# A change to a kernel

A Trainium2 kernel in raw Bass. Each change is traced through the code before it is run; then its result is given, and at the end why.

## The inputs

From the reference program:

~~~python
kernel_name = 'mk_xattn_ffn_d1_seqx_r8_ae4e09'
~~~

The reference program's inputs, by name, type and shape:

~~~text
x: float32 [8, 128, 128]
ctx_1024: float32 [8, 128, 128]
L0_xattn_wq: float32 [128, 128]
L0_xattn_bq: float32 [128]
L0_xattn_wk: float32 [128, 128]
L0_xattn_bk: float32 [128]
L0_xattn_wv: float32 [128, 128]
L0_xattn_bv: float32 [128]
L0_xattn_wo: float32 [128, 128]
L0_xattn_bo: float32 [128]
L0_ffn_norm_scale: float32 [128]
L0_ffn_gate_w: float32 [32, 128]
L0_ffn_gate_b: float32 [32]
L0_ffn_w1: float32 [32, 256, 128]
L0_ffn_b1: float32 [32, 256]
L0_ffn_w2: float32 [32, 128, 128]
L0_ffn_b2: float32 [32, 128]
~~~

## The kernel

This version passes the check below. Parts that the changes do not touch are left out, as marked.

~~~python
from contextlib import ExitStack
import numpy as np
import concourse.bass as bass
from concourse import mybir
F32 = mybir.dt.float32
BF16 = mybir.dt.bfloat16
I32 = mybir.dt.int32
U32 = mybir.dt.uint32
ALU = mybir.AluOpType
ACT = mybir.ActivationFunctionType
AX = mybir.AxisListType
P = 128
B = 8
D = 128
H = 16
DK = D // H
G = 4
HP = H // 2
E = 32
K = 4
FF = 128
TOK = B * P
C = 64
UNITS = 64
TILES = 48
PAIRS = TILES // 2
FIRST = E
SINGLES = E // 2
DOUBLE = UNITS - TILES
WB = 8
PE_ROWS = (1, 3, 5, 7)
U = 4
ITEMS = [(0,), (1,)] + [(2 * q, 2 * q + 1) for q in range(1, PAIRS)]
START = 3
BEFORE = [sum(map(len, ITEMS[:i])) for i in range(len(ITEMS) + 1)]
PARTS = ((0, 1), (1, 4), (4, 8))
ROW = D + 4
LIMIT = 7.0
ROUND = 3.0 * 2.0 ** 22
ALPHA = 1.702
EPS = 1e-5
C_ID, C_TRI, C_IOTA, C_BASE, C_CODE, C_P, C_DUMMY = 0, 128, 256, 288, 320, 352, 353
C_PAIR = C_DUMMY + TILES
C_NEXT, C_HALF, C_PART, C_MASK = C_PAIR + 1, C_PAIR + 2, C_PAIR + 3, C_PAIR + 4
C_BQ, C_BK, C_BV, C_END = C_MASK + 4, C_MASK + 8, C_MASK + 9, C_MASK + 11
C_BQF = C_MASK + 10
GH = H // G
SLOTS = 3
SUMMED = B - 3
def sent_back(i):
    return 16 * sum(len(ITEMS[j]) for j in range(i % U, i + 1, U))
def fetched(q):
    return 32 * (q // U + 1) - (16 if q % U == 0 else 0)
# ... lines 54 to 74 left out
def blank_rows():
    r = np.zeros((C, E, ROW), np.float32)
    r[:, :, D] = K * TOK + C * np.arange(E)[None, :] + np.arange(C)[:, None]
    return r
def build(nc, x, ctxT, wqkvT, woT, bo, scale, gateT, gate_b, w12T, b12, blank, consts, out):
    ctx = ExitStack()
    def sb(name, shape, dt=F32):
        return ctx.enter_context(nc.sbuf_tensor(name, shape, dt))
    def sem(name):
        return ctx.enter_context(nc.semaphore(name))
    with ctx:
        routed = nc.dram_tensor("routed", (E * TOK, ROW), F32, kind="Internal").ap()
        returned = nc.dram_tensor("returned", (K * TOK + C * E + TILES * P, D), F32, kind="Internal").ap()
# ... lines 88 to 98 left out
        cst = sb("cst", [P, C_END])
# ... lines 100 to 107 left out
        sel = sb("sel", [P, GH, P], BF16)
        id_bf = sb("id_bf", [P, P], BF16)
# ... lines 110 to 113 left out
        ident = cst[:, C_ID:C_ID + P]
# ... lines 115 to 125 left out
        mx = sb("mx", [P, G, 32], BF16)
        mx_words = mx[:, :, :].bitcast(F32)
        mx_parts = mx[:, :, :].rearrange("p g (c two) -> p g c two", two=2)
        mT_sb = sb("mT_sb", [P, P], BF16)
        pT = sb("pT", [P, 2, 2, HP // 2, P])
# ... lines 131 to 168 left out
        plan = sb("plan", [UNITS, 4])
        ecol = sb("ecol", [UNITS, 1])
        e_hot = sb("e_hot", [UNITS, E])
        junk = sb("junk", [UNITS, 2, E])
        base_i = sb("base_i", [UNITS, 1])
        cnt_i = sb("cnt_i", [UNITS, 1])
        a_i = sb("a_i", [UNITS, 1])
        m_i = sb("m_i", [UNITS, 1])
        r0_i = sb("r0_i", [UNITS, 1])
        diag = sb("diag", [UNITS, 4, UNITS])
        tab = sb("tab", [1, 2, UNITS], I32)
        inv = sb("inv", [P, 3, TILES])
        aside = sb("aside", [P, TILES])
        xt = sb("xt", [P, TILES, ROW])
        xtT = sb("xtT", [P, 2, 2, P])
        glu = sb("glu", [P, 2, 2, FF])
        lin = sb("lin", [P, 2, 2, FF])
        sg = sb("sg", [P, 2, 2, FF])
        gs = sb("gs", [P, 2, 2, FF])
        hid = sb("hid", [P, 2, 2, FF])
        hidT = sb("hidT", [P, 2, 2, P])
        dest_all = sb("dest_all", [P, TILES], U32)
        fin = w12_sb[:, :, :].rearrange("p e c -> p (e c)")[:, 0:B * K * D].rearrange("p (b k d) -> p b k d", b=B, k=K)
        acc = y_all
        y_slots = [pT[:, i // 2, 1, 2 * (i % 2):2 * (i % 2) + 2, :] for i in range(U)]
        scores = [ctx.enter_context(nc.psum_tensor(f"scores{i}", [P, 1024], F32)) for i in range(2)]
        bank = [scores[0][:, 0:512], scores[0][:, 512:1024], scores[1][:, 0:512], scores[1][:, 512:1024]]
        bank += [ctx.enter_context(nc.psum_tensor(f"bank{i}", [P, 512], F32))[:, :] for i in range(4, 8)]
        mT_ps = [bank[4][:, 0:P], bank[6][:, 0:P]]
        v_ps = bank[7][:, 0:2 * D].rearrange("p (r d) -> p r d", r=2)
        onT_ps = bank[6][:, P:2 * P]
        wo_ps = bank[5][:, P:P + D]
        tT_ps = bank[5][:, 2 * P:3 * P]
        g_ps = bank[5][:, 3 * P:3 * P + E]
        rank_ps = bank[6][:, 2 * P:2 * P + E]
        bo_ps = bank[5][:, 0:P]
        tT_late = bank[1][:, 0:P]
        g_late = bank[0][:, 0:E]
        cst_ld = sem("cst_ld")
        qa_mm = sem("qa_mm")
        qb_mm = sem("qb_mm")
        kT_mm = sem("kT_mm")
        v_mm = sem("v_mm")
        qa_done = sem("qa_done")
        qb_done = sem("qb_done")
        kT_done = sem("kT_done")
        max_done = [sem("max_done0"), sem("max_done1")]
        split_done = [sem("split_done0"), sem("split_done1")]
        bo_mm = sem("bo_mm")
        bo_done = sem("bo_done")
        mT_mm = [sem("mT_mm0"), sem("mT_mm1")]
        mT_done = [sem("mT_done0"), sem("mT_done1")]
        rows_done = sem("rows_done")
        wqkv_ld = sem("wqkv_ld")
        ln_ld = sem("ln_ld")
        wo_ld = sem("wo_ld")
        ffw_ld = sem("ffw_ld")
        bias_ld = sem("bias_ld")
        filled = sem("filled")
        const_set = sem("const_set")
        pool_set = sem("pool_set")
        st1_done = sem("st1_done")
# ... lines 231 to 253 left out
        on_done = sem("on_done")
        onT_mm = sem("onT_mm")
        onT_done = sem("onT_done")
        wo_mm = sem("wo_mm")
        x2_done = sem("x2_done")
# ... lines 259 to 319 left out
        def counts_of(e):
            return m_bf[:, max(e - SUMMED, 0), :]
        def table(engine, kind, row, start, count, top):
            _, vals = nc.values_load_multi_w_load_instructions(
                tab[0:1, row, bass.ds(start, count)], engines=(kind,), min_val=0, max_val=top,
                skip_runtime_bounds_check_because="the plan clamps the expert to E-1 and the row to the expert's")
            return list(vals)
        def load_starts(engine, j):
            starts = routed.rearrange("(e r) c -> r e c", e=E)[0:C]
            if j >= 2:
                engine.wait_ge(xs_ld[j % 2], 16 * (j // 2))
            engine.dma_start(xt[C:P, 4 * j:4 * j + 4, :], starts[:, 4 * j:4 * j + 4, :]).then_inc(xs_ld[j % 2], 16)
        def load_kept(engine, b):
            src = returned[0:K * TOK, :].rearrange("(b p k) d -> b p k d", k=K, p=P)
            engine.dma_start(fin[:, b, :, :], src[b]).then_inc(fin_ld[b], 16)
        def store_out(engine, b):
            engine.wait_ge(acc_done[b], K)
            engine.dma_start(out[b * P:(b + 1) * P, :], acc[:, b, :]).then_inc(out_st, 16)
        def weighted_sum(engine, bs):
            engine.wait_ge(w_done, 1)
            engine.wait_ge(xr_done, B)
            for k in range(K):
                for b in bs:
                    if k:
                        engine.wait_ge(acc_done[b], k)
                    else:
                        engine.wait_ge(fin_ld[b], 16)
                    engine.scalar_tensor_tensor(out=acc[:, b, :], in0=fin[:, b, k, :], scalar=w_all[:, b, k:k + 1],
                                                in1=acc[:, b, :] if k else xr[:, b, :],
                                                op0=ALU.mult, op1=ALU.add).then_inc(acc_done[b], 1)
        @block.sync
        def _(sp):
# ... lines 352 to 402 left out
        def _(pool):
            pool.memset(half_neg[:, :], -0.5).then_inc(pool_set, 1)
            pool.memset(v_ext[:, :, :, :], 0.0).then_inc(pool_set, 1)
            pool.memset(mx[:, :, :], 0.0).then_inc(pool_set, 1)
            pool.memset(rows[:, :, :, D:ROW], 0.0).then_inc(pool_set, 1)
            pool.memset(bias_tab[:, :], 0.0).then_inc(btab_set, 1)
# ... lines 409 to 411 left out
            def root_one(i):
                lo, hi = PARTS[i]
                pool.wait_ge(ve1_done, i + 1)
                pool.tensor_tensor(rs1[:, lo:hi], ve1[:, lo:hi], half_neg[:, 0:hi - lo], ALU.pow).then_inc(rs1_done, 1)
            def add_bo(lo, hi):
                pool.wait_ge(bo_done, 1)
                for b in range(lo, hi):
                    pool.tensor_tensor(xbo[:, b, :], x_sb[:, b, :], bo_full[:, :], ALU.add).then_inc(xbo_done, 1)
            root_one(0)
            root_one(1)
            pool.wait_ge(cst_ld, 16)
            pool.tensor_scalar(m_sum[:, :], cst[:, C_BASE:C_BASE + E], 1.0 / P, None, ALU.mult).then_inc(msum_done, 1)
            pool.tensor_scalar(less_base[:, :], cst[:, C_BASE:C_BASE + E], -1.0 / P, None, ALU.mult).then_inc(msum_done, 1)
            pool.tensor_scalar(oh_first[:, :], cst[:, C_IOTA:C_IOTA + E], cst[:, C_PART:C_PART + 1], None,
                               ALU.is_equal).then_inc(btab_set, 1)
            for i in range(3):
                pool.wait_ge(x_ld[i], 16)
# ... lines 429 to 436 left out
            def split_again():
                pool.wait_ge(s_mm[0], 4)
                pool.wait_ge(btab_part, 2)
                pool.wait_ge(bres_done, 1)
                pool.tensor_tensor(b_res[0:E, 1, :], b_res[0:E, 0, :], bias_tab[0:E, :], ALU.subtract).then_inc(bres_done, 1)
            def scatter(r, ks):
                pool.wait_ge(rows_done, r + 1)
                pool.wait_ge(pos_done, r + 1)
                pool.wait_ge(filled, 16)
                pool.sem_inc(pool_turn, 1)
                for k in ks:
                    pool.indirect_dma_start(
                        out=routed, out_offset=bass.IndirectOffsetOnAxis(ap=pos[:, r % SLOTS, k:k + 1], axis=0),
                        in_=rows[:, r % SLOTS, k, :], in_offset=None).then_inc(sent[r % SLOTS], 16)
            def root(c):
                if c >= 1:
                    pool.wait_ge(rows_done, c)
                    pool.wait_ge(g_done, c)
                if c < B - 2:
                    pool.wait_ge(mv2_done, c + 1)
                    pool.tensor_scalar(ve2[:, :], mv2[:, 1:2], 1.0 + EPS, EPS * EPS, ALU.mult,
                                       ALU.add).then_inc(ve2_done, 1)
                pool.wait_ge(ve2_done, c + 1)
                pool.tensor_tensor(rs2[:, :], ve2[:, :], half_neg[:, 0:1], ALU.pow).then_inc(rs2_done, 1)
            def write_codes(r):
                if r >= SLOTS:
                    pool.wait_ge(sent[r % SLOTS], 16 * K * (r // SLOTS))
                pool.sem_inc(pool_turn, 1)
                pool.tensor_copy(rows[:, r % SLOTS, :, D], cst[:, C_CODE + K * r:C_CODE + K * (r + 1)]).then_inc(code_set, 1)
            def add_counts(r):
                pool.wait_ge(rank_mm, r + 1)
                pool.tensor_tensor(m_sum[:, :], m_sum[:, :], counts_of(r), ALU.add).then_inc(msum_done, 1)
                pool.wait_ge(code_set, r + 1)
# ... lines 470 to 502 left out
        def _(act):
            act.dma_start(wqkv_sb[:, :], wqkvT).then_inc(wqkv_ld, 16)
            act.dma_start(cst[:, :], consts).then_inc(cst_ld, 16)
            ctx_rows = ctxT.rearrange("i (b t) -> i b t", b=B)
            act.dma_start(cT_all[:, 1:4, :], ctx_rows[:, 1:4]).then_inc(c_ld[1], 16)
            act.dma_start(bo_sb[:, :], bo.to_broadcast([P, D])).then_inc(ln_ld, 16)
            act.dma_start(sc_sb[:, :], scale.to_broadcast([P, D])).then_inc(ln_ld, 16)
            act.dma_start(gb_sb[:, :], gate_b.to_broadcast([P, E])).then_inc(ln_ld, 16)
            def copy(dst, src):
                return act.activation(dst, src, ACT.Copy)
            def by_row(src):
                return src.rearrange("p (b s) -> p b s", s=P)
            def take_y(i, src):
                lo, hi = PARTS[i]
                act.wait_ge(yT_mm, i + 1)
                copy(yT_all[:, lo:hi, :], by_row(src)).then_inc(yT_done, 1)
            def take_q(src):
                act.wait_ge(qa_mm, 1)
                for j in range(GH // 2):
                    act.activation(qm[:, 4:8, j, :], by_row(src), ACT.Identity, bias=cst[:, C_BQ + j:C_BQ + j + 1],
                                   scale=cst[:, C_MASK + j:C_MASK + j + 1]).then_inc(qa_done, 1)
            def take_k(i, src):
                lo, hi = PARTS[i]
                act.wait_ge(kT_mm, i + 1)
                act.activation(kT_sb[:, lo:hi, :], by_row(src), ACT.Identity,
                               bias=cst[:, C_BK:C_BK + 1]).then_inc(kT_done, 1)
            def take_v(r):
                act.wait_ge(v_mm, max(r + 1, 2))
                copy(v_ext[:, r % 2, :, 0:DK], v_ps[:, r % 2, :].rearrange("p (h d) -> p h d", h=H)).then_inc(v_done, 1)
            def round_bias(i):
                n = (3 - i) * E
                if i == 0:
                    act.wait_ge(bias_ld, 16)
                    act.wait_ge(btab_set, 1)
                else:
                    act.wait_ge(bres_done, i)
                src = b_res[0:n, i - 1, :] if i else b_sb[:, :]
                copy(bias_tab[0:n, :], src).then_inc(btab_part, 1)
            def exp_half(half, r):
                act.wait_ge(st_mm[half], r + 1)
                act.activation(pT[:, half, :, :, :], scores[half][:, :].rearrange("p (j i s) -> p j i s", j=2, i=HP // 2),
                               ACT.Exp, scale=float(DK) ** -0.5).then_inc(exp_done[half], 1)
            take_y(0, bank[0][:, 0:P])
            act.wait_ge(cst_ld, 16)
            take_k(0, bank[4][:, 0:P])
            def take_x2(c):
                act.wait_ge(tmp_done, c + 1)
                copy(x2[:, c, :], wo_ps).then_inc(x2_done, 1)
            def write_rows(c):
                if c >= SLOTS:
                    act.wait_ge(sent[c % SLOTS], 16 * K * (c // SLOTS))
                act.wait_ge(rs2_done, c + 1)
                act.activation(rows[:, c % SLOTS, :, 0:D], tmp[:, None, :].to_broadcast([P, K, D]), ACT.Copy,
                               scale=rs2[:, 0:1]).then_inc(rows_done, 1)
            def take_on(c):
                act.wait_ge(onT_mm, c + 1)
                copy(onT[:, :], onT_ps).then_inc(onT_done, 1)
            def take_o(b):
                act.wait_ge(pv_mm, b + 1)
                copy(oT[:, :, :], bank[7]).then_inc(oT_done, 1)
            def take_t(c, src):
                act.wait_ge(tT_mm, c + 1)
                copy(tT[:, :], src).then_inc(tT_done, 1)
            for s in range(B):
# ... lines 567 to 571 left out
                if b >= 0:
                    exp_half(1, b)
                act.wait_ge(mT_mm[0], a + 1)
                copy(mT_sb[0:64, :], mT_ps[0][0:64, :]).then_inc(mT_done[0], 1)
                if s == 0:
                    take_k(1, bank[6][:, P:4 * P])
# ... lines 578 to 588 left out
                if c >= 1:
                    take_t(c, tT_ps)
                act.wait_ge(mT_mm[1], a + 1)
                copy(mT_sb[64:128, :], mT_ps[1][64:128, :]).then_inc(mT_done[1], 1)
                if s == 0:
                    take_k(2, bank[7])
# ... lines 595 to 622 left out
            def take_rows(i):
                act.wait_ge(xtT_mm, i + 1)
                n = len(ITEMS[i])
                copy(xtT[:, i % 2, 0:n, :], bank[4 + i % 2][:, 0:n * P].rearrange("p (h s) -> p h s", h=n)).then_inc(xtT_done, 1)
# ... lines 627 to 647 left out
            def fetch(u):
                if u % 4 == 0:
                    second.extend(table(act, mybir.EngineType.Activation, 0, TILES + u, 4, E - 1))
                act.dma_start(wb[:, u // 2, u % 2, :], w12T[:, bass.ds(second[u], 1), :]).then_inc(wb_ld[u // 4], 16)
            def spread_weights(j):
                if j == 0:
                    act.wait_ge(w_done, 1)
                for m in (2 * j, 2 * j + 1):
                    r, k = m // K, m % K
                    act.activation(diag_w[:, r, k, :], ident, ACT.Copy,
                                   scale=w_all[:, PE_ROWS[r], k:k + 1]).then_inc(diag_w_done, 1)
# ... lines 659 to 677 left out
        def _(pe):
            def busy(k, b=7):
                for _ in range(k):
                    pe.matmul(bank[b], ones_bf[:, :], ones_bf[:, None, :].to_broadcast([P, 4, P]), start=True, stop=True)
            pe.wait_ge(const_set, 1)
            busy(9)
            def turn_y(i, dst):
                lo, hi = PARTS[i]
                pe.wait_ge(y_done, hi)
                for b in range(lo, hi):
                    ins = pe.transpose(dst[:, (b - lo) * P:(b - lo + 1) * P], y_all[:, b, :], ident)
                ins.then_inc(yT_mm, 1)
            def project_k(i, dst):
                lo, hi = PARTS[i]
                pe.wait_ge(c_ld[i], 16)
                pe.matmul(dst, wqkv_sb[:, D:2 * D], cT_all[:, lo:hi, :], start=True, stop=True).then_inc(kT_mm, 1)
            def project_q(i, dst):
                lo, hi = PARTS[i]
                pe.wait_ge(yT_done, i + 1)
                return pe.matmul(dst, wqkv_sb[:, 0:D], yT_all[:, lo:hi, :], start=True, stop=True)
            def project_v(r):
                pe.matmul(v_ps[:, r % 2, :], cT_all[:, r, :], wqkv_sb[:, 2 * D:3 * D], start=True, stop=True).then_inc(v_mm, 1)
            def group(g):
                return slice(32 * g, 32 * g + 32)
            def plain(g, r, j):
                return pe.matmul(bank[g][:, j * P:(j + 1) * P], qm[group(g), r, j, :], kT_sb[group(g), r, :],
                                 start=True, stop=True)
            def shift(g, j):
                pe.matmul(bank[g][:, j * P:(j + 1) * P], sel[group(g), j, :], mT_sb[group(g), :], start=True, stop=False)
            def shifted(g, r, j):
                return pe.matmul(bank[g][:, j * P:(j + 1) * P], kT_sb[group(g), r, :], qm[group(g), r, j, :],
                                 start=False, stop=True)
            def scores_block(half, row_plain, row_shifted):
                mine, other = (2 * half, 2 * half + 1), (2 - 2 * half, 3 - 2 * half)
                def shifts(j):
                    if row_shifted is not None:
                        for g in other:
                            shift(g, j)
                def products(j):
                    if row_shifted is not None:
                        for g in other:
                            ins = shifted(g, row_shifted, j)
                        if j == GH - 1:
                            ins.then_inc(st_mm[1 - half], 1)
                def plains(j):
                    if row_plain is not None:
                        for g in mine:
                            ins = plain(g, row_plain, j)
                        if j == GH - 1:
                            ins.then_inc(s_mm[half], 1)
                shifts(0)
                products(0)
                shifts(1)
                plains(0)
                plains(1)
                products(1)
                plains(2)
                shifts(2)
                plains(3)
                products(2)
                shifts(3)
                products(3)
            def weigh_values(half, par):
                for g in range(2):
                    for j in range(GH):
                        ins = pe.matmul(bank[7][32 * j:32 * j + 32, (2 * half + g) * P:(2 * half + g + 1) * P],
                                        v_ext[:, par, GH * (2 * half + g) + j, :], pT[:, half, g, j, :], start=True, stop=True)
                return ins
            def turn_max(half, r):
                pe.wait_ge(split_done[half], r + 1)
                pe.matmul(mT_ps[half][64 * half:64 * half + 64, :], mx[:, 2 * half:2 * half + 2, :], id_bf[:, :],
                          start=True, stop=True).then_inc(mT_mm[half], 1)
            def turn_on(c):
                pe.wait_ge(on_done, c + 1)
                pe.transpose(onT_ps, on[:, :], ident).then_inc(onT_mm, 1)
            def project_o(c):
                pe.wait_ge(xbo_done, c + 1)
                pe.matmul(wo_ps, ident, xbo[:, c, :], start=True, stop=False)
                pe.wait_ge(onT_done, c + 1)
                pe.matmul(wo_ps, onT[:, :], wo_sb[:, :], start=False, stop=True).then_inc(wo_mm, 1)
            def rank(e):
                pe.wait_ge(m_done, e + 1)
                pe.wait_ge(msum_done, min(e, SUMMED) + 2)
                pe.matmul(rank_ps, tri_bf[:, :], counts_of(e), start=True, stop=False)
                for late in range(SUMMED, e):
                    pe.matmul(rank_ps, ones_bf[:, :], counts_of(late), start=False, stop=False)
                pe.matmul(rank_ps, ones_bf[:, :], m_sum[:, :], start=False, stop=True).then_inc(rank_mm, 1)
            def turn_o(b):
                pe.wait_ge(oT_done, b + 1)
                for g in range(G):
                    ins = pe.transpose(bank[4][:, g * P:(g + 1) * P], oT[:, g, :], ident)
                ins.then_inc(o_mm, 1)
            def turn_t(c, dst):
                pe.wait_ge(tmp_done, c + 1)
                pe.transpose(dst, tmp[:, :], ident).then_inc(tT_mm, 1)
            def gate(c, dst):
                pe.wait_ge(tT_done, c + 1)
                pe.matmul(dst, tT[:, :], gate_sb[:, :], start=True, stop=True).then_inc(gate_mm, 1)
            pe.wait_ge(wqkv_ld, 16)
            project_k(0, bank[4][:, 0:P])
            pe.wait_ge(cst_ld, 16)
            turn_y(0, bank[0])
            busy(1)
            project_q(0, bank[2][:, 0:P]).then_inc(qb_mm, 1)
            busy(2)
            for s in range(B):
                a, b, c, e = s, s - 1, s - 2, s - 3
                if s == 0:
                    pe.wait_ge(kT_done, 1)
                    pe.wait_ge(qb_done, 1)
                if s == 1:
                    pe.wait_ge(kT_done, 2)
                    pe.wait_ge(qb_done, 4)
                if s == 4:
                    pe.wait_ge(qa_done, 2)
                    pe.wait_ge(qb_done, 8)
                if b >= 0:
                    pe.wait_ge(exp_done[0], b + 1)
                    pe.wait_ge(mT_done[1], b + 1)
                scores_block(0, a, b if b >= 0 else None)
                if s == 0:
                    scores_block(1, 0, None)
                    turn_y(1, bank[5])
                    project_k(1, bank[6][:, P:4 * P])
                    project_v(0)
                    project_v(1)
                    pe.wait_ge(const_set, 4)
                    turn_max(0, 0)
                    project_q(1, bank[5][:, 0:3 * P]).then_inc(qb_mm, 1)
                if s == 1:
                    pe.wait_ge(const_set, 5)
                    pe.wait_ge(wo_ld, 32)
                    pe.matmul(bo_ps, cst[:, C_BV:C_BV + 1].to_broadcast([P, P]), wo_sb[:, :],
                              start=True, stop=True).then_inc(bo_mm, 1)
                    pe.wait_ge(kT_done, 3)
                if c >= 0:
                    turn_on(c)
                if b >= 0:
                    if b >= 1:
                        pe.wait_ge(oT_done, b)
                    pe.wait_ge(v_done, b + 2 if b + 2 < B else B)
                    weigh_values(0, b % 2)
                if c >= 0:
                    if c >= 1:
                        pe.wait_ge(g_done, c)
                        project_o(c)
                if s >= 1:
                    turn_max(0, a)
                if b >= 0:
                    pe.wait_ge(exp_done[1], b + 1)
                    weigh_values(1, b % 2).then_inc(pv_mm, 1)
                if e >= 0:
                    rank(e)
                pe.wait_ge(mT_done[0], a + 1)
                scores_block(1, a if s else None, a)
                if s == 0:
                    pe.wait_ge(kT_done, 2)
                    turn_max(1, 0)
                    pe.wait_ge(v_done, 2)
                    project_k(2, bank[7])
                else:
                    if s == 1:
                        pe.wait_ge(bo_done, 1)
                        turn_y(2, bank[5])
                    if c == 0:
                        pe.wait_ge(qa_done, 2)
                        pe.wait_ge(qb_done, 8)
                        project_o(0)
                    turn_o(b)
                    if a < B - 1:
                        project_v(a + 1)
                    if c >= 1:
                        pe.wait_ge(x2_done, c + 1)
                        turn_t(c, tT_ps)
                    if e >= 0:
                        pe.wait_ge(plhot_done, e + 1)
                    turn_max(1, a)
                    if s == 1:
                        project_q(2, bank[5]).then_inc(qa_mm, 1)
                    if c == 0:
                        pe.wait_ge(x2_done, 1)
                        turn_t(c, tT_ps)
                    if c >= 0:
                        gate(c, g_ps)
            pe.wait_ge(exp_done[0], B)
            pe.wait_ge(mT_done[1], B)
            turn_on(B - 2)
            scores_block(0, None, B - 1)
            pe.wait_ge(onT_done, B - 1)
            rank(B - 3)
            pe.wait_ge(g_done, B - 2)
            project_o(B - 2)
            pe.wait_ge(oT_done, B - 1)
            weigh_values(0, (B - 1) % 2)
            pe.wait_ge(exp_done[1], B)
            weigh_values(1, (B - 1) % 2).then_inc(pv_mm, 1)
            turn_t(B - 2, tT_late)
            busy(1, 3)
            turn_o(B - 1)
            gate(B - 2, g_late)
            busy(2, 3)
            pe.wait_ge(plhot_done, B - 2)
            turn_on(B - 1)
            pe.wait_ge(x2_done, B - 1)
            busy(2, 3)
            project_o(B - 1)
            rank(B - 2)
            busy(3, 3)
            turn_t(B - 1, tT_late)
            busy(2, 3)
            pe.wait_ge(g_done, B - 1)
            gate(B - 1, g_late)
            busy(5, 3)
            pe.wait_ge(plhot_done, B - 1)
            rank(B - 1)
            pe.matmul(bank[7][0:UNITS, 0:E], ones_bf[:, 0:UNITS], m_sum[:, :], start=True, stop=False)
            for late in range(SUMMED, B):
                pe.matmul(bank[7][0:UNITS, 0:E], ones_bf[:, 0:UNITS], counts_of(late), start=False, stop=False)
            pe.matmul(bank[7][0:UNITS, 0:E], ones_bf[:, 0:UNITS], less_base[:, :], start=False, stop=True).then_inc(cnt_mm, 1)
            pe.wait_ge(plan_step, 2)
            busy(9)
            pe.wait_ge(diag_done, 1)
            pe.wait_ge(plhot_done, B)
            pe.matmul(bank[6][:, 0:4 * UNITS], ones_f[0:UNITS, :], diag[:, :, :], start=True, stop=True).then_inc(plan_mm, 1)
            def turn_rows(i):
                q = ITEMS[i][0] // 2
                if i == 0:
                    pe.wait_ge(first_ld, 16)
                else:
                    pe.wait_ge(xa_ld[q % U], fetched(q))
                if q >= SINGLES:
                    pe.wait_ge(xb_ld[(q - SINGLES) % 2], 32 * ((q - SINGLES) // 2 + 1))
                else:
                    pe.wait_ge(xs_ld[q // 2 % 2], 16 * (q // 4 + 1))
                for h, t in enumerate(ITEMS[i]):
                    ins = pe.transpose(bank[4 + i % 2][:, h * P:(h + 1) * P], xt[:, t, 0:D], ident)
                ins.then_inc(xtT_mm, 1)
            def bias(dst, t, cols):
                q, h = t // 2, t % 2
                u = TILES + 2 * (q - SINGLES) + h
                hot_b = oh_unit[:, u:u + 1] if q >= SINGLES else oh_first[:, t:t + 1]
                pe.matmul(dst[0:C, :], oh_unit[:, t:t + 1].to_broadcast([P, C]), bias_tab[:, cols], start=True, stop=False)
                pe.matmul(dst[C:P, :], hot_b.to_broadcast([P, C]), bias_tab[:, cols], start=True, stop=False)
            def product(dst, t, src, cols):
                q, h = t // 2, t % 2
                w_b = wb[:, q - SINGLES, h, cols] if q >= SINGLES else w12_sb[:, t, cols]
                pe.matmul(dst[0:C, :], src[:, 0:C], w12_sb[:, bass.ds(first_of[t], 1), cols], start=False, stop=True)
                return pe.matmul(dst[C:P, :], src[:, C:P], w_b, start=False, stop=True)
            def pstep(i):
                par = i % 2
# ... lines 928 to 945 left out
                if i >= 1:
# ... lines 947 to 955 left out
                    for h in range(len(ITEMS[i - 1])):
                        pe.transpose(bank[6 + h][:, 0:P], hid[:, 1 - par, h, :], ident).then_inc(hidT_mm, 1)
                    if START <= i < len(ITEMS) - 1:
                        pe.wait_ge(xtT_done, i)
                        turn_rows(i + 1)
                    for h, t in enumerate(ITEMS[i - 1]):
                        if h:
                            bias(sums[h], t, slice(2 * FF, 2 * FF + D))
                        pe.wait_ge(hidT_done, BEFORE[i - 1] + h + 1)
                        ins = product(sums[h], t, hidT[:, 1 - par, h, :], slice(2 * FF, 2 * FF + D))
                    ins.then_inc(y_mm, 1)
            pe.wait_ge(ffw_ld, 16 * B)
# ... lines 968 to 986 left out
            for i, b in enumerate(PE_ROWS):
                pe.matmul(bank[i][:, 0:D], ident, xr[:, b, :], start=True, stop=False)
            busy(24)
            for i, b in enumerate(PE_ROWS):
                pe.wait_ge(fin_ld[b], 16)
                for k in range(K):
                    ins = pe.matmul(bank[i][:, 0:D], diag_w[:, i, k, :], fin[:, b, k, :], start=False, stop=k == K - 1)
                ins.then_inc(weighed_mm, 1)
        @block.vector
        def _(dve):
            dve.memset(ones_bf[:, :], 1.0).then_inc(const_set, 1)
            dve.memset(ones_f[:, :], 1.0).then_inc(const_set, 1)
            def stats(lo, hi):
                for b in range(lo, hi):
                    dve.bn_stats(st1[:, b, :], x_sb[:, b, :]).then_inc(st1_done, 1)
            def variance(lo, hi):
                for b in range(lo, hi):
                    dve.wait_ge(st1_done, b + 1)
                    dve.bn_aggr(mv1[:, b, :], st1[:, b, :]).then_inc(mv1_done, 1)
                dve.wait_ge(mv1_done, hi)
                dve.tensor_scalar(ve1[:, lo:hi], mv1[:, lo:hi, 1], EPS, None, ALU.add).then_inc(ve1_done, 1)
            def normalise(i):
                dve.wait_ge(rs1_done, i + 1)
                for b in range(*PARTS[i]):
                    dve.tensor_scalar(y_all[:, b, :], x_sb[:, b, :], mv1[:, b, 0:1], rs1[:, b:b + 1],
                                      ALU.subtract, ALU.mult).then_inc(y_done, 1)
            def take_q(r, src, js):
                shape = [P, js.stop - js.start, P]
                dve.scalar_tensor_tensor(out=qm[:, r, js, :], in0=src[:, None, :].to_broadcast(shape),
                                         scalar=cst[:, C_BQF:C_BQF + 1],
                                         in1=cst[:, C_MASK + js.start:C_MASK + js.stop, None].to_broadcast(shape),
                                         op0=ALU.add, op1=ALU.mult).then_inc(qb_done, 1)
            dve.wait_ge(x_ld[0], 16)
            stats(0, 1)
            variance(0, 1)
            normalise(0)
            dve.wait_ge(x_ld[1], 16)
            stats(1, 4)
            variance(1, 4)
            dve.wait_ge(cst_ld, 16)
            dve.wait_ge(qb_mm, 1)
            take_q(0, bank[2][:, 0:P], slice(0, GH))
            normalise(1)
            dve.tensor_copy(id_bf[:, :], ident).then_inc(const_set, 1)
            dve.tensor_scalar(sel[:, :, :], cst[:, C_IOTA:C_IOTA + GH, None].to_broadcast([P, GH, P]),
                              cst[:, C_PAIR:C_PAIR + 1], -1.0, ALU.is_equal, ALU.mult).then_inc(const_set, 1)
            def row_max(half, r):
                mine = slice(2 * half, 2 * half + 2)
                dve.wait_ge(s_mm[half], r + 1)
                if r >= 1:
                    dve.wait_ge(mT_mm[half], r)
                dve.tensor_reduce(mx_words[:, mine, 0:GH], scores[half][:, :].rearrange("p (g j t) -> p g j t", g=2, j=GH),
                                  AX.X, ALU.max).then_inc(max_done[half], 1)
                dve.wait_ge(max_done[half], r + 1)
                dve.tensor_tensor(mx_parts[:, mine, 0:GH, 0], mx_words[:, mine, 0:GH], mx_parts[:, mine, 0:GH, 1],
                                  ALU.subtract).then_inc(split_done[half], 1)
            def row_counts(e):
                dve.wait_ge(hot_done, e + 1)
                if e <= SUMMED:
                    dve.wait_ge(msum_done, e + 2)
                with nc.allow_low_precision(reason="sums of at most four zeros and ones are exact"):
                    dve.tensor_reduce(counts_of(e), hot[:, :, :].rearrange("p k e -> p e k"), AX.X,
                                      ALU.add).then_inc(m_done, 1)
            def row_stats(c):
                dve.wait_ge(wo_mm, c + 1)
                dve.bn_stats(st2[:, :], wo_ps).then_inc(st2_done, 1)
                dve.wait_ge(st2_done, c + 1)
                if c >= 1:
                    dve.wait_ge(ve2_done, c)
                dve.bn_aggr(mv2[:, :], st2[:, :]).then_inc(mv2_done, 1)
                if c >= B - 2:
                    dve.wait_ge(mv2_done, c + 1)
                    dve.wait_ge(rs2_done, c)
                    dve.tensor_scalar(ve2[:, :], mv2[:, 1:2], 1.0 + EPS, EPS * EPS, ALU.mult, ALU.add).then_inc(ve2_done, 1)
            def row_scaled(c):
                dve.wait_ge(mv2_done, c + 1)
                if c >= 1:
                    dve.wait_ge(tT_mm, c)
                    dve.wait_ge(rows_done, c)
                dve.scalar_tensor_tensor(out=tmp[:, :], in0=wo_ps, scalar=mv2[:, 0:1],
                                         in1=sc_sb[:, :], op0=ALU.subtract, op1=ALU.mult).then_inc(tmp_done, 1)
            def row_places(e):
                dve.wait_ge(rank_mm, e + 1)
                dve.tensor_tensor(pl_hot[:, :, :], hot[:, :, :], rank_ps[:, None, :].to_broadcast([P, K, E]),
                                  ALU.mult).then_inc(plhot_done, 1)
                dve.wait_ge(plhot_done, e + 1)
                if e >= SLOTS:
                    dve.wait_ge(sent[e % SLOTS], 16 * K * (e // SLOTS))
                with nc.allow_low_precision(reason="row numbers below 2**15 are exact"):
                    dve.tensor_reduce(pos[:, e % SLOTS, :], pl_hot[:, :, :], AX.X, ALU.add).then_inc(pos_done, 1)
            def row_values(b):
                o16 = bank[4].rearrange("p (h d) -> p h d", h=H)
                dve.wait_ge(o_mm, b + 1)
                dve.reciprocal(rden[:, :, :], o16[:, :, DK:DK + 1]).then_inc(rden_done, 1)
                dve.wait_ge(rden_done, b + 1)
                if b >= 1:
                    dve.wait_ge(onT_mm, b)
                dve.tensor_tensor(on[:, :].rearrange("p (h d) -> p h d", h=H), o16[:, :, 0:DK],
                                  rden[:, :, :].to_broadcast([P, H, DK]), ALU.mult).then_inc(on_done, 1)
            def row_choice(c, src):
                dve.wait_ge(gate_mm, c + 1)
                dve.wait_ge(rs2_done, c + 1)
                dve.scalar_tensor_tensor(out=g_sb[:, :], in0=src, scalar=rs2[:, 0:1], in1=gb_sb[:, :],
                                         op0=ALU.mult, op1=ALU.add).then_inc(g_done, 1)
                dve.wait_ge(g_done, c + 1)
                dve.sem_inc(dve_turn, 1)
                dve.max(top[:, c, :], g_sb[:, :]).then_inc(top_done, 1)
                dve.wait_ge(top_done, c + 1)
                dve.max_index(topi[:, :], top[:, c, :], g_sb[:, :]).then_inc(topi_done, 1)
                dve.wait_ge(topi_done, c + 1)
                dve.tensor_tensor(hot[:, :, :], cst[:, None, C_IOTA:C_IOTA + E].to_broadcast([P, K, E]),
                                  topi[:, 0:K, None].to_broadcast([P, K, E]), ALU.is_equal).then_inc(hot_done, 1)
            dve.wait_ge(pool_set, 4)
            for s in range(B):
                a, b, c, e = s, s - 1, s - 2, s - 3
                row_max(0, a)
                if s == 1:
                    dve.wait_ge(bo_mm, 1)
                    dve.wait_ge(ln_ld, 48)
                    dve.tensor_tensor(bo_full[:, :], bo_ps, bo_sb[:, :], ALU.add).then_inc(bo_done, 1)
                    normalise(2)
                if s == 2:
                    dve.wait_ge(qa_done, 2)
                    for r in range(4, 8):
                        take_q(r, bank[5][:, (r - 4) * P:(r - 3) * P], slice(GH // 2, GH))
                if e >= 0:
                    row_counts(e)
                if c >= 1:
                    row_stats(c)
                    row_scaled(c)
                if e >= 0:
                    row_places(e)
                row_max(1, a)
                if c == 0:
                    row_stats(c)
                    row_scaled(c)
                if s == 0:
                    dve.wait_ge(qb_mm, 2)
                    for r in range(1, 4):
                        take_q(r, bank[5][:, (r - 1) * P:r * P], slice(0, GH))
                    dve.wait_ge(x_ld[2], 16)
                    stats(4, 8)
                    variance(4, 8)
                    dve.tensor_copy(tri_bf[:, :], cst[:, C_TRI:C_TRI + P]).then_inc(const_set, 1)
                    dve.memset(ones_e[:, :], 1.0).then_inc(const_set, 1)
                if b >= 0:
                    row_values(b)
# ... lines 1134 to 1147 left out
            row_places(B - 1)
            dve.tensor_tensor(ew[:, :, :], top[:, :, 0:K], top[:, :, 0:1].to_broadcast([P, B, K]),
                              ALU.subtract).then_inc(wsub_done, 1)
            dve.wait_ge(cnt_mm, 1)
            dve.tensor_scalar(share[:, :], bank[7][0:UNITS, 0:E], 1.0 / C, 0.5 / C - 0.5 - 1.0 / C, ALU.mult,
                              ALU.add).then_inc(plan_step, 1)
            dve.tensor_copy(cnt[:, :], bank[7][0:UNITS, 0:E]).then_inc(plan_step, 1)
# ... lines 1155 to 1158 left out
            dve.wait_ge(plan_step, 4)
            dve.tensor_tensor_scan(incl[:, :], ones_e[:, :], nt[:, :], 0.0, ALU.mult, ALU.add).then_inc(plan_step, 1)
            dve.wait_ge(plan_step, 5)
            dve.tensor_tensor(excl[:, :], incl[:, :], nt[:, :], ALU.subtract).then_inc(plan_step, 1)
            dve.tensor_scalar(past[:, :], incl[:, :], cst[0:UNITS, C_P:C_P + 1], None, ALU.is_le).then_inc(plan_step, 1)
            dve.wait_ge(plan_step, 7)
            dve.tensor_reduce(ecol[:, :], past[:, :], AX.X, ALU.add).then_inc(plan_step, 1)
            dve.wait_ge(plan_step, 8)
            dve.tensor_scalar(plan[:, 0:1], ecol[:, :], float(E - 1), None, ALU.min).then_inc(plan_step, 1)
            dve.wait_ge(plan_step, 9)
            dve.tensor_scalar(e_hot[:, :], cst[0:UNITS, C_IOTA:C_IOTA + E], plan[:, 0:1], None,
                              ALU.is_equal).then_inc(plan_step, 1)
            dve.wait_ge(plan_step, 10)
            dve.tensor_tensor_reduce(out=junk[:, 0, :], in0=e_hot[:, :], in1=excl[:, :], scale=1.0, scalar=0.0,
                                     op0=ALU.mult, op1=ALU.add, accum_out=base_i[:, :]).then_inc(plan_step, 1)
            dve.tensor_tensor_reduce(out=junk[:, 1, :], in0=e_hot[:, :], in1=cnt[:, :], scale=1.0, scalar=0.0,
                                     op0=ALU.mult, op1=ALU.add, accum_out=cnt_i[:, :]).then_inc(plan_step, 1)
            dve.wait_ge(plan_step, 12)
            dve.tensor_scalar(a_i[:, :], base_i[:, :], cst[0:UNITS, C_NEXT:C_NEXT + 1], -float(C), ALU.subtract,
                              ALU.mult).then_inc(plan_step, 1)
            dve.tensor_scalar(m_i[:, :], cnt_i[:, :], -float(C), 0.0, ALU.add, ALU.max).then_inc(plan_step, 1)
            dve.wait_ge(plan_step, 14)
            dve.tensor_tensor(r0_i[:, :], a_i[:, :], m_i[:, :], ALU.min).then_inc(plan_step, 1)
            dve.wait_ge(plan_step, 15)
            dve.scalar_tensor_tensor(out=plan[:, 1:2], in0=plan[:, 0:1], scalar=float(TOK), in1=r0_i[:, :],
                                     op0=ALU.mult, op1=ALU.add).then_inc(plan_step, 1)
            dve.tensor_tensor(plan[:, 2:3], a_i[:, :], r0_i[:, :], ALU.subtract).then_inc(plan_step, 1)
            dve.tensor_tensor(plan[:, 3:4], cnt_i[:, :], r0_i[:, :], ALU.subtract).then_inc(plan_step, 1)
            dve.wait_ge(plan_step, 18)
            dve.tensor_tensor(diag[:, :, :], cst[0:UNITS, None, C_ID:C_ID + UNITS].to_broadcast([UNITS, 4, UNITS]),
                              plan[:, :, None].to_broadcast([UNITS, 4, UNITS]), ALU.mult).then_inc(diag_done, 1)
            dve.wait_ge(plan_mm, 1)
            tab_flat = tab[:, :, :].rearrange("p a i -> p (a i)")
            known = UNITS + FIRST
            dve.tensor_copy(tab_flat[:, 0:known], bank[6][0:1, 0:known]).then_inc(tab_done, 1)
            dve.tensor_scalar(oh_unit[:, :], bank[6][:, 0:UNITS], cst[:, C_PART:C_PART + 1], None,
                              ALU.is_equal).then_inc(inv_done, 1)
            fours = tab_flat[:, known:2 * UNITS].rearrange("p (d i) -> p d i", i=4)
            for a in range(2):
# ... lines 1198 to 1200 left out
            for part, units in ((slice(0, C), slice(0, TILES)), (slice(C, P), slice(TILES, UNITS))):
                low, high = (bank[6][part, a * UNITS:(a + 1) * UNITS][:, units] for a in (2, 3))
                n = units.stop - units.start
                dve.tensor_scalar(inv[part, 0, 0:n], low, cst[part, C_HALF:C_HALF + 1], None, ALU.is_gt).then_inc(inv_done, 1)
                dve.tensor_scalar(inv[part, 1, 0:n], high, cst[part, C_HALF:C_HALF + 1], None,
                                  ALU.is_le).then_inc(inv_done, 1)
# ... lines 1207 to 1211 left out
            dve.wait_ge(btab_set, 3)
            dve.tensor_tensor(aside[0:C, :], inv[0:C, 2, :], cst[0:C, C_DUMMY:C_DUMMY + TILES], ALU.mult).then_inc(aside_done, 1)
            dve.tensor_tensor(aside[C:P, FIRST:TILES], inv[C:P, 2, 0:DOUBLE], cst[C:P, C_DUMMY + FIRST:C_DUMMY + TILES],
                              ALU.mult).then_inc(aside_done, 1)
            dve.wait_ge(aside_done, 2)
            dve.wait_ge(x2_done, B)
# ... lines 1218 to 1229 left out
            dve.tensor_tensor(w_all[:, :, :], ew[:, :, :], rsw[:, :, None].to_broadcast([P, B, K]),
                              ALU.mult).then_inc(w_done, 1)
            def pstep(i):
                par, n, t = i % 2, len(ITEMS[i]), ITEMS[i][0]
# ... lines 1234 to 1240 left out
                dve.wait_ge(sg_done, i + 1)
                dve.tensor_tensor(gs[mine], glu[mine], sg[mine], ALU.mult).then_inc(gs_done, 1)
                dve.wait_ge(gs_done, i + 1)
                if i >= 2:
                    dve.wait_ge(hidT_mm, BEFORE[i - 1])
                dve.scalar_tensor_tensor(out=hid[mine], in0=lin[mine], scalar=1.0, in1=gs[mine],
                                         op0=ALU.add, op1=ALU.mult).then_inc(hid_done, 1)
            def residual(b):
                if b == 0:
                    dve.wait_ge(rs3_done, 1)
                    dve.tensor_scalar(a3[:, :], rs3[:, :], 1.0, None, ALU.add).then_inc(a3_done, 1)
                    dve.tensor_tensor(c3[:, :], mv3[:, :, 0], rs3[:, :], ALU.mult).then_inc(a3_done, 1)
                    dve.wait_ge(a3_done, 2)
                dve.tensor_scalar(xr[:, b, :], x2[:, b, :], a3[:, b:b + 1], c3[:, b:b + 1],
                                  ALU.mult, ALU.subtract).then_inc(xr_done, 1)
            for i in range(len(ITEMS)):
                pstep(i)
# ... lines 1258 to 1262 left out
def kernel(x, ctx_1024, L0_xattn_wq, L0_xattn_bq, L0_xattn_wk, L0_xattn_bk, L0_xattn_wv, L0_xattn_bv,
# ... lines 1264 to 1270 left out
    arrays = {
# ... lines 1272 to 1279 left out
        "b12": np.tile(np.concatenate([b1, b2], axis=1), (3, 1)),
# ... lines 1281 to 1285 left out
    args = {k: nc.dram_tensor(f"in_{k}", v.shape, mybir.dt.from_np(v.dtype), kind="ExternalInput").ap()
            for k, v in arrays.items()}
    out = nc.dram_tensor("out_0", (TOK, D), F32, kind="ExternalOutput").ap()
# ... lines 1289 to 1292 left out
~~~

## The check

Each version is built for the chip and then run in the instruction-level simulator with its race detector on. The run must end, and the outputs must be finite and agree with the reference within bounds. A version can fail by a data race, a semaphore race, a deadlock, NaN or inf, wrong values, a read of memory that it has not written, or a refusal by the build. The simulator fills memory that was never written with NaN and refuses most reads of bytes that still belong to an earlier tile.

## Change 1, to the kernel above

~~~diff
--- before.py
+++ after.py
@@ -745,8 +745,11 @@
                 return ins
             def turn_max(half, r):
                 pe.wait_ge(split_done[half], r + 1)
-                pe.matmul(mT_ps[half][64 * half:64 * half + 64, :], mx[:, 2 * half:2 * half + 2, :], id_bf[:, :],
-                          start=True, stop=True).then_inc(mT_mm[half], 1)
+                if r == 0:
+                    pe.matmul(mT_ps[half][64 * half:64 * half + 64, :], mx[:, 2 * half:2 * half + 2, :], id_bf[:, :],
+                              start=True, stop=True).then_inc(mT_mm[half], 1)
+                else:
+                    pe.matmul(mT_ps[half], mx[:, :, :], id_bf[:, :], start=True, stop=True).then_inc(mT_mm[half], 1)
             def turn_on(c):
                 pe.wait_ge(on_done, c + 1)
                 pe.transpose(onT_ps, on[:, :], ident).then_inc(onT_mm, 1)
@@ -810,8 +813,6 @@
                     pe.matmul(bo_ps, cst[:, C_BV:C_BV + 1].to_broadcast([P, P]), wo_sb[:, :],
                               start=True, stop=True).then_inc(bo_mm, 1)
                     pe.wait_ge(kT_done, 3)
-                if c >= 0:
-                    turn_on(c)
                 if b >= 0:
                     if b >= 1:
                         pe.wait_ge(oT_done, b)
@@ -859,9 +860,9 @@
                         turn_t(c, tT_ps)
                     if c >= 0:
                         gate(c, g_ps)
+                    turn_on(b)
             pe.wait_ge(exp_done[0], B)
             pe.wait_ge(mT_done[1], B)
-            turn_on(B - 2)
             scores_block(0, None, B - 1)
             pe.wait_ge(onT_done, B - 1)
             rank(B - 3)
@@ -1020,16 +1021,15 @@
             stats(0, 1)
             variance(0, 1)
             normalise(0)
+            dve.wait_ge(cst_ld, 16)
+            dve.tensor_copy(id_bf[:, :], ident).then_inc(const_set, 1)
+            dve.tensor_scalar(sel[:, :, :], cst[:, C_IOTA:C_IOTA + GH, None].to_broadcast([P, GH, P]),
+                              cst[:, C_PAIR:C_PAIR + 1], -1.0, ALU.is_equal, ALU.mult).then_inc(const_set, 1)
+            dve.wait_ge(qb_mm, 1)
+            take_q(0, bank[2][:, 0:P], slice(0, GH))
             dve.wait_ge(x_ld[1], 16)
             stats(1, 4)
             variance(1, 4)
-            dve.wait_ge(cst_ld, 16)
-            dve.wait_ge(qb_mm, 1)
-            take_q(0, bank[2][:, 0:P], slice(0, GH))
-            normalise(1)
-            dve.tensor_copy(id_bf[:, :], ident).then_inc(const_set, 1)
-            dve.tensor_scalar(sel[:, :, :], cst[:, C_IOTA:C_IOTA + GH, None].to_broadcast([P, GH, P]),
-                              cst[:, C_PAIR:C_PAIR + 1], -1.0, ALU.is_equal, ALU.mult).then_inc(const_set, 1)
             def row_max(half, r):
                 mine = slice(2 * half, 2 * half + 2)
                 dve.wait_ge(s_mm[half], r + 1)
@@ -1100,6 +1100,8 @@
             for s in range(B):
                 a, b, c, e = s, s - 1, s - 2, s - 3
                 row_max(0, a)
+                if s == 0:
+                    normalise(1)
                 if s == 1:
                     dve.wait_ge(bo_mm, 1)
                     dve.wait_ge(ln_ld, 48)
~~~

### Trace

1. Hunks in order.
 - `turn_max`: for r >= 1 the stationary operand becomes all of `mx` and the output all 128 partitions of `mT_ps[half]` (bank 4 or bank 6, columns 0:128). r = 0 keeps the half form.
 - PE loop: `turn_on(c)` leaves the middle of step s.
 - PE loop end: `turn_on(b)` is added in the `else` branch (s >= 1), after `gate`. It writes `onT_ps = bank[6][:, P:2 * P]`. The later `turn_on(B - 2)` goes.
 - DVE prologue: `id_bf` and `sel` move before `take_q(0)`, `take_q(0)` moves before `stats(1, 4)`, and `normalise(1)` leaves.
 - DVE loop: `normalise(1)` runs at s == 0 after `row_max(0, 0)`.

2. Shapes of the new matmul. `mx` is [P, 4, 32], so there are 128 stationary columns. The moving operand `id_bf` is [P, 128] and the output is [128, 128] fp32, 512 bytes inside one bank. `start=True, stop=True` accumulates nothing. ACT still copies only `mT_ps[0][0:64]` and `mT_ps[1][64:128]`, whose values come from the same columns as before. The operands are legal.

3. Does `turn_max(0, r)` read groups 2 and 3 of `mx` while DVE writes them? `row_max(1, r)` waits for `s_mm[1]` >= r + 1. For r >= 1 that count comes from `scores_block(1, a, a)`, which PE issues after `turn_max(0, a)`; the Trainium skill says matmuls start and complete in program order. The previous write, `row_max(1, r - 1)`, is covered because PE already waited `split_done[1]` >= r in `turn_max(1, r - 1)`. At r = 0 `scores_block(1, 0, None)` comes earlier, and there the old half-width form stays. Closed.

4. Does `turn_max(1, r)` read groups 0 and 1 under a write? `row_max(0, r + 1)` waits `s_mm[0]` >= r + 2, from the next step's `scores_block(0, ...)`, after `turn_max(1, r)`. `row_max(0, r)` was waited for in `turn_max(0, r)`. The last trip, r = 7, has no later writer. Closed.

5. New quadrants in bank 4: `turn_max(0, a)` now also writes partitions 64:128, which `row_values` reads through `o16`. `split_done[0]` >= a + 1 comes from `row_max(0, a)`, which follows the previous step's `row_values` on the in-order DVE queue. PE later waits `mT_done[0]` >= a + 1 before `turn_o(b)` overwrites the bank. Closed.

6. New quadrants 0 and 1 of bank 6 in `turn_max(1, a)`: the other users are `rank_ps` (DVE reads) and `onT_ps` (ACT reads). PE waits `plhot_done` >= e + 1 just before. `project_o(c)` waits `onT_done` >= c + 1 earlier in the step, for c = 0 as well. Closed.

7. DVE prologue. `const_set` still counts 2 for the ones, 3 for `id_bf`, 4 for `sel`, 5 and 6 later, matching the PE waits for 4 and 5. `cst_ld` is waited before `id_bf`. `take_q(0)` needs `qb_mm` 1, which PE gives after `yT_done` 1, from `normalise(0)` alone.

8. Does the moved `normalise(1)` form a cycle? `row_max(0, 0)` needs `s_mm[0]` 1; PE issues `scores_block(0, 0, None)` on `kT_done` 1 and `qb_done` 1. Only after that block and `scores_block(1, 0, None)` does `turn_y(1)` wait for `y_done` 4. `rs1_done` 2 needs `ve1_done` 2, from `variance(1, 4)`, already run. No cycle.

9. Does the new `turn_on(b)` deadlock? It waits `on_done` >= b + 1. `row_values(b)` in DVE step s needs `o_mm` b + 1, issued earlier by `turn_o(b)`, and for b >= 1 `onT_mm` b, from the previous step's end. Counts run b = 0 at s = 1 through b = 6 at s = 7, and `turn_on(B - 1)` remains for 7. No count is lost.

10. Bank 6 at the new place. Before, `turn_on(c)` stood after the step's `pe.wait_ge(mT_done[1], b + 1)`, so ACT's copy out of `mT_ps[1]` had ended. Now, in step s, PE issues `turn_max(1, a)` into bank 6, then at most `turn_t`, `gate` and `turn_on(b)`, the last writing bank 6 columns 128:256 on all partitions. ACT's `copy(mT_sb[64:128, :], mT_ps[1][64:128, :])` reads bank 6, partitions 64:128, once `mT_mm[1]` reaches a + 1. Is that read finished before `turn_on(b)`?

11. Test each wait between them.
 - s = 1: only `project_q(2, bank[5])` lies between, then `on_done` >= 1. `row_values(0)` waits `o_mm` 1, issued before `turn_max(1, 1)`; nothing there comes from ACT's copy.
 - s = 4 (a = 4, b = 3, c = 2): `gate(2)` waits `tT_done` >= 3. On ACT, `take_t(c, tT_ps)` stands before the wait for `mT_mm[1]` and the copy, so `tT_done` 3 says nothing of that copy. `on_done` >= 4 follows `row_max(1, 4)`, `o_mm` 4 and `onT_mm` 3; none implies `mT_done[1]` 5.
 - s = 7: the same, with `on_done` 7. `mT_done[1]` >= B is waited for only after the loop.
 At s = 2, `x2_done` and the c = 0 transpose may order it; those ACT lines are left out. That does not help the other steps.

12. Bytes are disjoint (columns 0:128 against 128:256), but the Trainium skill says a TensorE write and a ScalarE read in one bank and quadrant collide even at disjoint columns, and must be guarded by bank and quadrant. Quadrants 2 and 3 of bank 6 are shared here. The retained `plhot_done` wait before `turn_max(1, a)` guards the same kind of disjoint-column pair.

13. Weighing: the `mx` reads, bank 4 and the prologue close, and no deadlock appears. What remains is `turn_on(b)` writing bank 6 with no wait on `mT_done[1]`, unordered from s = 1 on and repeated in most steps. The forecast is a PSUM bank conflict reported as a data race; values would otherwise be unchanged.

Verdict before the run: it fails with a data race (chance of passing: 12 in 100).

### Result

The version failed with a data race.

~~~text
PsumBankConflict: PSUM bank conflict (core 0): PE WRITE(bank6) and the earlier Activation READ(bank6) both use PSUM bank 6, partitions 64-95, and nothing orders them: the earlier instruction is Activation instruction #23 and engine PE is only synchronized with Activation instructions through #22.
Prior Instruction I-1113 : ACT Activation wait:S[mT_mm1]>=2 out=[dt.bfloat16@mT_sb_set+8192:[[128, 64], [1, 128]]] in=[dt.float32@bank6_set+32768:[[512, 64], [1, 128]], 0, 1, 0] func=ActivationFunctionType.Copy  update:S[mT_done1]++1
Current Instruction I-1870 :  PE Matmult wait:S[on_done]>=1 out=[dt.float32@bank6_set+128:[[512, 128], [1, 128]]] in=[dt.float32@cst_set:[[416, 128], [1, 128]], dt.float32@on_set:[[128, 128], [1, 128]]] start_tensor_calc=True stop_tensor_calc=True is_transpose=True tile_size=(128, 128) tile_position=(0, 0)  update:S[onT_mm]++1
~~~

## Trying a fix

Step 10 found this fault and steps 11 and 12 confirm it. I-1113 is ACT's copy of `mT_ps[1]`, which raises `mT_done1`. I-1870 is the PE transpose in `turn_on(0)`, held only by `on_done` >= 1. The repair supplies `mT_done[1]` >= a + 1 before `turn_on(b)`.

~~~diff
--- before.py
+++ after.py
@@ -861,4 +861,5 @@
                     if c >= 0:
                         gate(c, g_ps)
+                    pe.wait_ge(mT_done[1], a + 1)
                     turn_on(b)
             pe.wait_ge(exp_done[0], B)
~~~

The wait orders ACT's bank 6 read before every moved transpose. It adds no increment, and the next step's head or the code after the loop already asked PE for the same count, after the same `turn_max`, `project_q`, `turn_t` and `gate`, so a deadlock is unlikely. The older bank 6 readers are held by `plhot_done` and `onT_done`. The remaining risk is a second fault in the moved prologue or in left-out ACT lines; passing is likely. Chance of passing: 90 in 100.

The patched version passed the check.

The pass confirms that the missing order was ACT's bank 6 copy before `turn_on(b)`; the patched version was not run on a chip. It cures the fault and gives up only the overlap of that copy with the transpose. One correction: "The older bank 6 readers are held by `plhot_done` and `onT_done`" leaves out `take_k(1)`, held by `pe.wait_ge(kT_done, 2)`. No other printed place needs the same wait.

## Why change 1 failed

The rule is the Trainium skill's PSUM page: a TensorE write and a ScalarE read in one bank and quadrant collide even at disjoint columns. In the passing kernel `turn_on(c)` stood one step later, behind `pe.wait_ge(mT_done[1], b + 1)`, and `turn_on(B - 2)` behind the wait for B. A chip would be harmed if the two overlap in time (not run).

The trace in hindsight. The forecast was right. Step 11 decided it; its s = 1 case is the reported pair. Step 10 is false in "at most `turn_t`, `gate` and `turn_on(b)`": at s = 1 `project_q(2, bank[5])` also lies between, as step 11 then says. Step 6 is false in "the other users are `rank_ps` (DVE reads) and `onT_ps` (ACT reads)": `project_k(1, bank[6][:, P:4 * P])` also writes bank 6 and `take_k(1)` reads it; `pe.wait_ge(kT_done, 2)` at s == 1 closes that. Step 11 leaves s = 2 open on left-out ACT lines, and the results do not settle it. The patched version keeps the wide `turn_max`, the prologue order and the late `turn_on(b)`, so its pass supports steps 3 to 5 and 7 to 9 in the simulator.

To carry over. When a PE write is moved earlier past a semaphore wait, list every tensor in its PSUM bank and quadrants, disjoint columns included, and check that the remaining waits still cover each other engine's latest access there.
